# A change to a kernel

A Trainium2 kernel in raw Bass. Each change is traced through the code before it is run; then its result is given, and at the end why.

## The inputs

The reference program's inputs, by name, type and shape:

~~~text
x: float32 [1250, 512]
src: int32 [20000]
dst: int32 [20000]
edge_attr_4: float32 [20000, 4]
edge_attr_8: float32 [20000, 8]
L0_gnn_Wq: float32 [512, 512]
L0_gnn_Wk: float32 [512, 512]
L0_gnn_Wv: float32 [512, 512]
L0_gnn_Wo: float32 [512, 512]
L0_gnn_ln1_g: float32 [512]
L0_gnn_ln1_b: float32 [512]
L0_gnn_ln2_g: float32 [512]
L0_gnn_ln2_b: float32 [512]
L0_gnn_W1: float32 [512, 256]
L0_gnn_b1: float32 [256]
L0_gnn_W2: float32 [256, 512]
L0_gnn_b2: float32 [512]
L0_ffn_gate_w: float32 [8, 512]
L0_ffn_gate_b: float32 [8]
L0_ffn_w1: float32 [8, 512, 2048]
L0_ffn_b1: float32 [8, 2048]
L0_ffn_w2: float32 [8, 2048, 512]
L0_ffn_b2: float32 [8, 512]
L1_gnn_W_up0: float32 [128, 128]
L1_gnn_W_up1: float32 [128, 128]
L1_gnn_W_mlp1: float32 [8, 64]
L1_gnn_W_mlp2: float32 [64, 64]
L1_gnn_W_mlp3: float32 [64, 64]
L1_gnn_W_mlp4: float32 [64, 512]
L1_gnn_W_out0: float32 [256, 128]
L1_gnn_W_out1: float32 [256, 128]
L1_ffn_Wr_sp: float32 [512, 8]
L1_ffn_br_sp: float32 [8]
L1_ffn_Wr_fq: float32 [512, 8]
L1_ffn_br_fq: float32 [8]
L1_ffn_Ws1: float32 [512, 256]
L1_ffn_bs1: float32 [256]
L1_ffn_Ws2: float32 [256, 512]
L1_ffn_bs2: float32 [512]
L1_ffn_W1_sp: float32 [8, 512, 256]
L1_ffn_b1_sp: float32 [8, 256]
L1_ffn_W2_sp: float32 [8, 256, 512]
L1_ffn_b2_sp: float32 [8, 512]
L1_ffn_W1_fq: float32 [8, 512, 256]
L1_ffn_b1_fq: float32 [8, 256]
L1_ffn_W2_fq: float32 [8, 256, 512]
L1_ffn_b2_fq: float32 [8, 512]
~~~

## The kernel

This version passes the check below. Parts that the changes do not touch are left out, as marked.

~~~python
import math
from contextlib import ExitStack
import concourse.bass as bass
from concourse import mybir
F32 = mybir.dt.float32
F16 = mybir.dt.float16
F32R = mybir.dt.float32r
I32 = mybir.dt.int32
U32 = mybir.dt.uint32
ALU = mybir.AluOpType
ACT = mybir.ActivationFunctionType
X_AXIS = mybir.AxisListType.X
NODES, DIM, EDGES = 1250, 512, 20000
P = 125
TILES = NODES // P
KC = DIM // 128
HEADS, DK = 8, 64
# ... lines 18 to 46 left out
def gnn_moe_gnn_moe(nc, I, out):
    top = ExitStack()
# ... lines 49 to 52 left out
    def tile_in(stack):
        return lambda name, shape, dt=F32: stack.enter_context(nc.sbuf_tensor(fresh(name), shape, dt))
# ... lines 55 to 57 left out
    def sems_in(stack):
        def allocate(*names):
            handles = [nc.alloc_semaphore(name=fresh(n)) for n in names]
            stack.callback(finished.extend, handles)
            return handles
        return allocate
# ... lines 64 to 78 left out
    with top:
        sb = tile_in(top)
        X = sb("X", [P, TILES, DIM])
        ident = sb("ident", [128, 128])
        ones = sb("ones", [128, 128])
        before = sb("before", [128, 128])
        earlier = sb("earlier", [128, 128])
# ... lines 86 to 89 left out
        def order_edges(pos, recs):
            with ExitStack() as st:
                sb, pb = tile_in(st), bank_in(st)
                loaded, consts, routed, rows_ready, totals, filled, fill_ready = sems_in(st)(
# ... lines 94 to 102 left out
                base, grp, gI, start = (sb("base", [P, TILES]), sb("grp", [P, TILES]),
                                        sb("gI", [P, TILES], I32), sb("start", [P, TILES]))
# ... lines 105 to 109 left out
                with nc.Block() as block:
                    @block.sync
                    def _(sp):
                        sp.dma_start(srcI[:], I["src"].rearrange("(p c) -> p c", p=P)).then_inc(loaded, 16)
                        sp.dma_start(dstI[:], I["dst"].rearrange("(p c) -> p c", p=P)).then_inc(loaded, 16)
# ... lines 115 to 187 left out
        def layer_norm(src, dst, gain=None, shift=None, add_to=None, turned_to=None, chunks=None, pool_work=None):
            with ExitStack() as st:
                sb = tile_in(st)
                stats_done, root_done, steps, params, applied = sems_in(st)(
# ... lines 192 to 197 left out
                pe_part, act_part = turning(st, dst, turned_to, chunks, applied) if turned_to is not None else (None, None)
                with nc.Block() as block:
# ... lines 200 to 209 left out
                    def _(dve):
# ... lines 211 to 219 left out
                        if gain is None:
                            for t in range(TILES):
                                nc.vector.tensor_scalar(dst[:, t, :], src[:, t, :], mv[:, t, 0:1], rstd[:, t:t + 1],
                                                        ALU.subtract, ALU.mult).then_inc(applied, 1)
                        else:
                            dve.wait_ge(params, 32)
                            for t in range(TILES):
                                step(nc.vector.scalar_tensor_tensor(out=dst[:, t, :], in0=src[:, t, :], scalar=mv[:, t, 0:1],
                                                                    in1=gainB[:], op0=ALU.subtract, op1=ALU.mult))
                                nc.vector.scalar_tensor_tensor(out=dst[:, t, :], in0=dst[:, t, :], scalar=rstd[:, t:t + 1],
                                                               in1=shiftB[:], op0=ALU.mult, op1=ALU.add).then_inc(applied, 1)
                        if add_to is not None:
                            for t in range(TILES):
                                dve.wait_ge(applied, t + 1)
                                nc.vector.tensor_tensor(add_to[:, t, :], dst[:, t, :], add_to[:, t, :], ALU.add)
                    @block.scalar
                    def _(act):
                        act.wait_ge(stats_done, 1)
                        nc.scalar.activation(root[:], mv[:, :, 1], ACT.Sqrt, bias=tiny[:P, :]).then_inc(root_done, 1)
                        if act_part is not None:
                            act_part(act)
        def turning(stack, src, dst, chunks, ready=None):
            chunks = chunks or [lambda t, k=k: src[:, t, 128 * k:128 * (k + 1)] for k in range(KC)]
            ps = bank_in(stack)("ps", [128, 4, 512])
            turned, moved = sems_in(stack)("turned", "moved")
            n = len(chunks)
            def pe_part(pe):
                for t in range(TILES):
                    if ready is not None:
                        pe.wait_ge(ready, t + 1)
                    if t >= 4:
                        pe.wait_ge(moved, t - 3)
                    for k in range(n):
                        last = nc.tensor.transpose(ps[:, t % 4, P * k:P * (k + 1)], chunks[k](t), ident[:P, :P])
                    last.then_inc(turned, 1)
            def act_part(act):
                for t in range(TILES):
                    act.wait_ge(turned, t + 1)
                    nc.scalar.activation(dst[:, :, P * t:P * (t + 1)],
# ... lines 259 to 270 stand in the diff
            scattered = sems_in(stack)("rec_scattered0", "rec_scattered1")
            pos_st = [tile_in(stack)(f"pos_st{b}", [P, COLS], I32) for b in range(2)]
            rec_st = [tile_in(stack)(f"rec_st{b}", [P, COLS, REC]) for b in range(2)]
            def columns(pool, c, b, first):
                m = 2 * c + b
                if not first:
                    pool.wait_ge(scattered[b], 16 * COLS * c)
                    pool.sem_inc(tick, 1)
                nc.gpsimd.tensor_copy(pos_st[b][:], pos[:, bass.ds(m * COLS, COLS)]).then_inc(staged, 1)
                nc.gpsimd.tensor_copy(rec_st[b][:], recs[:, bass.ds(m * COLS, COLS), :]).then_inc(staged, 1)
                pool.wait_ge(staged, 2 * (m + 1))
                pool.sem_inc(tick, 1)
                for k in range(COLS):
                    pool.indirect_dma_start(
                        out=rec_dram, out_offset=bass.IndirectOffsetOnAxis(ap=pos_st[b][:, k:k + 1], axis=0),
                        in_=rec_st[b][:, k, :], in_offset=None).then_inc(scattered[b], 16)
            def part(first, end):
                def program(pool):
                    start = first
# ... lines 290 to 293 left out
                    with pool.Fori(start, end) as c:
# ... lines 295 to 301 left out
        def qkv(HT, KT, V, pool_work):
            with ExitStack() as st:
                sb, pb = tile_in(st), bank_in(st)
                wload, done, moved, upper_moved, v_moved, q_stored = sems_in(st)(
# ... lines 306 to 316 left out
                with nc.Block() as block:
                    @block.sync
                    def _(sp):
                        for i, name in enumerate(("L0_gnn_Wq", "L0_gnn_Wk", "L0_gnn_Wv")):
                            sp.dma_start(W[i][:], I[name].rearrange("(k p) n -> p k n", p=128)).then_inc(wload, 16)
                        for j in range(KC):
                            sp.wait_ge(moved, (j + 1) * len(CHUNKS))
                            for half in range(2):
                                sp.dma_start(q_dram[:, 2 * j + half, :], QT[DK * half:DK * (half + 1), j, :]).then_inc(q_stored, 16)
# ... lines 326 to 344 left out
                    def _(act):
                        for n, job in enumerate(jobs):
                            act.wait_ge(done, n + 1)
                            which, j, c0, cn = job
                            if which == 0:
                                nc.scalar.activation(QT[:, j, c0:c0 + cn], ps[:, n % 8, 0:cn], ACT.Copy,
                                                     scale=1.0 / math.sqrt(DK)).then_inc(moved, 1)
# ... lines 352 to 356 left out
                            else:
                                nc.scalar.activation(V[:, j, :], ps[:P, n % 8, :], ACT.Copy).then_inc(v_moved, 1)
# ... lines 359 to 369 left out
        def count_edges(LA, has):
            with ExitStack() as st:
                sb, pb = tile_in(st), bank_in(st)
                RECS = sb("recs_in", [128, GROUPS, EPP, REC])
                loaded, cols, hot, counted, added, cleared, zeroed = sems_in(st)(
# ... lines 375 to 379 left out
                with nc.Block() as block:
# ... lines 381 to 392 left out
                    def _(dve):
                        def add_counts(block, g, par):
# ... lines 395 to 397 left out
                            nc.vector.tensor_tensor(acc, acc, ps[:P, par, 0:NODES], ALU.add).then_inc(added, 1)
                        nc.vector.memset(ps[:, 1, 0:NODES], 0.0).then_inc(added, 1)
                        nc.vector.memset(LA[:], 0.0).then_inc(cleared, 1)
# ... lines 401 to 417 left out
                    def _(pe):
                        pe.sem_inc(counted, RING)
# ... lines 420 to 430 left out
            with ExitStack() as st:
                sb = tile_in(st)
                least, logs, done = sems_in(st)("counts_floored", "logs_ready", "log_steps")
                low, lg = sb("low", [P, 2, NODES]), sb("lg", [P, 2, NODES])
                with nc.Block() as block:
                    @block.vector
                    def _(dve):
                        step = Chain(dve, done)
                        for t in range(TILES):
                            step(nc.vector.tensor_reduce(has[:, t:t + 1], LA[:, t, :], X_AXIS, ALU.max))
                        step(nc.vector.tensor_scalar(has[:], has[:], 0.5, None, ALU.is_ge))
                        nc.vector.tensor_scalar(low[:, 0, :], LA[:, 0, :], 2.0 ** -60, None, ALU.max).then_inc(least, 1)
                        for t in range(TILES):
                            if t + 1 < TILES:
                                nc.vector.tensor_scalar(low[:, (t + 1) % 2, :], LA[:, t + 1, :], 2.0 ** -60, None,
                                                        ALU.max).then_inc(least, 1)
                            dve.wait_ge(logs, t + 1)
                            step(nc.vector.tensor_scalar(LA[:, t, :], lg[:, t % 2, :], 1.0, 2.5e28, ALU.add, ALU.mult))
                            step(nc.vector.tensor_tensor(LA[:, t, :], LA[:, t, :], lg[:, t % 2, :], ALU.min))
                    @block.scalar
                    def _(act):
                        for t in range(TILES):
                            act.wait_ge(least, t + 1)
# ... lines 454 to 481 stand in the diff
                        def stage(i, par):
                            sp.wait_ge(upper_ready, 2 * i + 1)
# ... lines 484 to 498 stand in the diff
                        pool.sem_inc(tiles_scored, 2)
                        with pool.Fori(0, TILES // 2) as r:
                            for par in range(2):
                                i = 2 * r + par
                                pool.wait_ge(q_loaded, 32 * (i + 1))
                                pool.wait_ge(tiles_scored, i + 1)
                                pool.sem_inc(tick, 1)
                                nc.gpsimd.tensor_copy(QS[par][:, 0, :, 0:P], QF[:]).then_inc(upper_ready, 1)
                                pool.wait_ge(upper_ready, 2 * (i + 1))
# ... lines 508 to 510 left out
                                pool.sem_inc(q_split[par], 1)
                    @block.tensor
                    def _(pe):
                        def scores(par, h, pairs):
                            if h == 0:
                                pe.wait_ge(q_split[par], pairs)
                            for c0, cn in CHUNKS:
                                for part in range(2):
                                    last = nc.tensor.matmul(score_ps[:P, c0:c0 + cn], QS[par][:, part, h, 0:P],
                                                            KT[:, h, c0:c0 + cn], start=part == 0, stop=part == 1)
                            last.then_inc(scored, 1)
                            if h == HEADS - 1:
                                pe.wait_ge(scored, HEADS * (2 * pairs - 1 + par))
                                pe.sem_inc(tiles_scored, 1)
                        def turn(h):
                            for s in range(TILES):
                                last = nc.tensor.transpose(turn_ps[:P, 128 * s:128 * s + P],
# ... lines 528 to 568 stand in the diff
                            nc.vector.tensor_scalar(mx[:, par, h:h + 1], mx[:, par, h:h + 1], -1.0, None,
# ... lines 570 to 605 stand in the diff
                            act.wait_ge(shifted, n + 1)
                            nc.scalar.activation(S[:, h % 2, :], S[:, h % 2, :], ACT.Exp, bias=mx[:, par, h:h + 1],
# ... lines 608 to 630 stand in the diff
                loaded, done, moved = sems_in(st)("w_loaded", "product_done", "product_moved")
                W = sb("Wnm", [128, k_chunks, DIM])
                ps = pb("ps", [128, 4, 512])
                biasB = sb("biasB", [P, DIM]) if bias is not None else None
                with nc.Block() as block:
                    if pool_work is not None:
                        block.gpsimd(pool_work)
                    @block.sync
                    def _(sp):
                        sp.dma_start(W[:], weights.rearrange("(k p) n -> p k n", p=128)).then_inc(loaded, 16)
# ... lines 641 to 653 left out
                    def _(dve):
# ... lines 655 to 657 left out
                        for t in range(TILES):
                            dve.wait_ge(done, t + 1)
                            nc.vector.tensor_tensor(dst[:, t, :], ps[:P, t % 4, :], add[:, t, :], ALU.add).then_inc(moved, 1)
                            n += 1
                            if bias is not None:
                                dve.wait_ge(moved, n)
                                nc.vector.tensor_tensor(dst[:, t, :], dst[:, t, :], biasB[:], ALU.add).then_inc(moved, 1)
                                n += 1
        def feature_major_layer(srcT, weights, bias, dstT, m_chunks, function, sync_work=None, pool_work=None):
            with ExitStack() as st:
                sb, pb = tile_in(st), bank_in(st)
                loaded, turned, bias_ready, done, moved = sems_in(st)(
# ... lines 670 to 674 left out
                with nc.Block() as block:
# ... lines 676 to 684 left out
                    def _(pe):
                        pe.wait_ge(loaded, 32)
                        nc.tensor.transpose(ps[:, 3, 0:m_chunks], braw[:], ident[:m_chunks, :m_chunks]).then_inc(turned, 1)
# ... lines 688 to 697 left out
                    def _(act):
                        act.wait_ge(turned, 1)
                        nc.scalar.activation(bT[:], ps[:, 3, 0:m_chunks], ACT.Copy).then_inc(bias_ready, 1)
# ... lines 701 to 705 left out
        def gate(srcT, weights, weights_are_rows, bias, probs, best, bestI):
# ... lines 707 to 709 left out
            with ExitStack() as st:
                sb, pb = tile_in(st), bank_in(st)
                loaded, turned, w_ready, done, logits_in, exped, steps = sems_in(st)(
# ... lines 713 to 719 left out
                with nc.Block() as block:
# ... lines 721 to 744 left out
                    def _(act):
                        if weights_are_rows:
                            act.wait_ge(turned, 1)
                            nc.scalar.activation(W[:], ps[:, 1, 0:KC * EXPERTS].rearrange("p (k e) -> p k e", k=KC),
                                                 ACT.Copy).then_inc(w_ready, 1)
# ... lines 750 to 772 left out
        def place_choices(best, bestI, weight, slot_in, slot_out, sync_work):
            SPLIT = 32
            with ExitStack() as st:
                sb, pb = tile_in(st), bank_in(st)
                steps, numbered, w8_ready, turned, first_out, rows_in, compared, ranked = sems_in(st)(
                    "place_steps", "nodes_numbered", "w8_ready", "turned", "first_out", "rows_in", "compared", "ranked")
                zeroed, upper_in, lower_in = sems_in(st)("zeroed", "upper_in", "lower_in")
# ... lines 780 to 793 left out
                with nc.Block() as block:
# ... lines 795 to 800 left out
                    def _(dve):
# ... lines 802 to 816 left out
                        dve.sem_inc(w8_ready, 1)
# ... lines 818 to 824 left out
                        for n in range(2 * TILES):
# ... lines 826 to 838 left out
                            dve.sem_inc(compared, 1)
# ... lines 840 to 913 left out
        def experts0(first):
            with ExitStack() as st:
# ... lines 916 to 933 left out
                with nc.Block() as block:
# ... lines 935 to 971 left out
                    def _(pe):
# ... lines 973 to 1021 left out
                        PAIRS = EXPERTS // 2
# ... lines 1023 to 1132 left out
        def messages(MSG):
            HID = 64
            with ExitStack() as st:
# ... lines 1136 to 1159 left out
                with nc.Block() as block:
# ... lines 1161 to 1290 left out
                    def _(dve):
# ... lines 1292 to 1326 left out
                        with dve.Fori(0, GROUPS // 2) as r:
                            for par in range(2):
# ... lines 1329 to 1335 left out
                                for t in range(EPP):
# ... lines 1337 to 1347 left out
                                    nc.vector.scalar_tensor_tensor(out=dot[:, t % 2, 1, :], in0=s[:, 2, :], scalar=y[:, 2:3],
                                                                   in1=dot[:, t % 2, 0, :], op0=ALU.mult, op1=ALU.add).then_inc(dots, 1)
# ... lines 1350 to 1352 left out
                                    nc.vector.scalar_tensor_tensor(out=dot[:, t % 2, 2, :], in0=s[:, 3, :], scalar=y[:, 3:4],
                                                                   in1=dot[:, t % 2, 1, :], op0=ALU.mult, op1=ALU.add).then_inc(dots, 1)
                                    nc.vector.tensor_tensor(pr[:, 1:4, :], w[:, 2:3, :].to_broadcast([128, 3, MUL]), s[:, 1:4, :], ALU.mult)
                                    dve.wait_ge(dots, n + 3)
                                    nc.vector.tensor_tensor(pr[:, 5, :], w[:, 3, :], dot[:, t % 2, 2, :], ALU.mult).then_inc(products, 1)
# ... lines 1358 to 1362 left out
        def mix_out(MSG):
            with ExitStack() as st:
                sb, pb = tile_in(st), bank_in(st)
                loaded, turned, moved, done, added = sems_in(st)("w_loaded", "turned", "turned_moved", "mixed", "added")
# ... lines 1367 to 1369 left out
                with nc.Block() as block:
# ... lines 1371 to 1374 left out
                    pairs = [((0, 7), 0)] + [((4 + i, 1 + i), 2) for i in range(3)]
# ... lines 1376 to 1399 left out
                    def _(act):
                        for t in range(TILES):
                            if t >= 2:
                                act.wait_ge(done, t - 1)
                            for half in range(2):
                                act.wait_ge(turned, 2 * t + half + 1)
                                nc.scalar.activation(mT[:, t % 2, 4 * half:4 * half + 4, :],
                                                     turn_ps[:, 2 * (t % 2) + half, 0:4 * P].rearrange("p (c n) -> p c n", c=4),
                                                     ACT.Copy).then_inc(moved, 1)
                    @block.vector
                    def _(dve):
                        scale = 1 / (math.sqrt(2 * MUL) * 10.0)
                        for t in range(TILES):
                            dve.wait_ge(done, t + 1)
                            xs, xv = X[:, t, 0:MUL], X[:, t, MUL:DIM].rearrange("p (v m) -> p m v", m=3)
                            nc.vector.scalar_tensor_tensor(out=xs, in0=ps[:P, t % 2, 0:MUL], scalar=scale, in1=xs,
                                                           op0=ALU.mult, op1=ALU.add).then_inc(added, 1)
                            nc.vector.scalar_tensor_tensor(out=xv, in0=ps[:P, t % 2, MUL:DIM].rearrange("p (m v) -> p m v", m=3),
                                                           scalar=scale, in1=xv, op0=ALU.mult, op1=ALU.add).then_inc(added, 1)
        def place_nodes(chosen, slots, expertI):
            with ExitStack() as st:
                sb, pb = tile_in(st), bank_in(st)
                steps, oh_ready, totals = sems_in(st)("place_steps", "one_hots_ready", "totals_ready")
# ... lines 1423 to 1429 left out
                with nc.Block() as block:
                    @block.vector
                    def _(dve):
                        step = Chain(dve, steps)
                        step(nc.vector.tensor_copy(idxF[:], chosen))
                        nc.vector.tensor_tensor(oh[:], count[:P, 0:EXPERTS].unsqueeze(1).to_broadcast(wide),
                                                idxF[:].unsqueeze(2).to_broadcast(wide), ALU.is_equal).then_inc(oh_ready, 1)
# ... lines 1437 to 1463 left out
        def experts1(expertI):
# ... lines 1465 to 1467 left out
            with ExitStack() as st:
                sb, pb = tile_in(st), bank_in(st)
                loaded = sems_in(st)(*[f"unit_loaded{u}" for u in range(UNITS)])
                stored = sems_in(st)(*[f"unit_stored{u}" for u in range(UNITS)])
                b_loaded, b_turned, b_ready, x_turned, x_moved, hid_done, hid_moved, y_done, y_moved, y_free, tick = sems_in(st)(
# ... lines 1473 to 1482 left out
                with nc.Block() as block:
# ... lines 1484 to 1487 left out
                    def _(sp):
# ... lines 1489 to 1492 left out
                        sp.sem_inc(y_moved, UNITS)
                        with sp.Fori(0, ITERS) as r:
                            for u in range(UNITS):
# ... lines 1496 to 1498 left out
                                sp.sem_inc(tick, 1)
                                sp.dma_start(xe[u][:], xin1[bank][bass.ds((2 * r + u // 2) * LANES, LANES), :]).then_inc(loaded[u], 16)
# ... lines 1501 to 1507 left out
                    def _(pool):
                        with pool.Fori(0, ITERS) as r:
                            for u in range(UNITS):
                                pool.wait_ge(y_moved, UNITS * (r + 1) + u + 1)
                                pool.sem_inc(tick, 1)
# ... lines 1513 to 1515 left out
                                pool.sem_inc(y_free, 1)
                    @block.tensor
                    def _(pe):
                        pe.wait_ge(b_loaded, 32)
                        nb = 2 * EXPERTS * FC
                        nc.tensor.transpose(y_ps[:, 0, 0:nb], b1raw[:], ident[:nb, :nb]).then_inc(b_turned, 1)
# ... lines 1522 to 1556 left out
                    def _(act):
                        act.wait_ge(b_turned, 1)
                        nc.scalar.activation(b1T[:], y_ps[:, 0, 0:2 * EXPERTS * FC].rearrange("p (e m) -> p e m", m=FC),
                                             ACT.Copy).then_inc(b_ready, 1)
                        act.wait_ge(b_ready, 1)
                        with act.Fori(0, ITERS) as r:
                            for s in range(UNITS + 1):
                                if s < UNITS:
# ... lines 1565 to 1568 left out
                                    nc.scalar.activation(xT[:, s % 2, :, :], turn_ps[:, s % 2, :].rearrange("p (k n) -> p k n", k=KC),
                                                         ACT.Copy).then_inc(x_moved, 1)
                                if s >= 1:
# ... lines 1572 to 1577 left out
                                    for m in range(FC):
                                        nc.scalar.activation(hid[:, u % 2, m, :], hid_ps[:, u % 2, 128 * m:128 * (m + 1)], ACT.Gelu,
                                                             bias=b1T[:, bass.ds(e + EXPERTS * (u % 2), 1), m:m + 1].rearrange("p a b -> p (a b)")
                                                             ).then_inc(hid_moved, 1)
                    @block.vector
                    def _(dve):
                        dve.sem_inc(y_free, UNITS)
                        with dve.Fori(0, ITERS) as r:
                            for u in range(UNITS):
                                dve.wait_ge(y_done, UNITS * r + u + 1)
                                dve.wait_ge(y_free, UNITS * r + u + 1)
# ... lines 1589 to 1595 stand in the diff
                with ExitStack() as early:
                    sb2 = tile_in(early)
                    pos, recs = sb2("pos", [P, ECOLS], I32), sb2("recs", [P, ECOLS, REC])
                    order_edges(pos, recs)
                    records = record_scatter(early, pos, recs)
                    HT = sb2("HT", [128, KC, NODES])
                    layer_norm(X, X, turned_to=HT, pool_work=records(0, 3))
# ... lines 1603 to 1617 stand in the diff
                node_major_product(hT, I["L0_gnn_W2"], 2, R, bias=I["L0_gnn_b2"], add=R)
                layer_norm(R, R, I["L0_gnn_ln2_g"], I["L0_gnn_ln2_b"], add_to=X)
        recycle()
        with ExitStack() as moe:
            sb1 = tile_in(moe)
            best, bestI = sb1("best", [P, TILES, 8]), sb1("bestI", [P, TILES, 8], U32)
            weight = sb1("weight", [P, TILES, 2])
            slot_in, slot_out = sb1("slot_in", [P, TILES, 2], I32), sb1("slot_out", [P, TILES, 2], I32)
            weights_of_first, load_first_weights = first_weights(moe)
            with ExitStack() as routing:
                sb2 = tile_in(routing)
                N, NT, probs = sb2("N", [P, TILES, DIM]), sb2("NT", [128, KC, NODES]), sb2("probs", [P, TILES, EXPERTS])
# ... lines 1630 to 1636 left out
        with ExitStack() as graph:
            sb1 = tile_in(graph)
            with ExitStack() as up:
                sb2 = tile_in(up)
                N, NT = sb2("N", [P, TILES, DIM]), sb2("NT", [128, KC, NODES])
                layer_norm(X, N, turned_to=NT, chunks=[lambda t: N[:, t, 0:MUL]] + [lambda t, m=m: N[:, t, MUL + m:DIM:3] for m in range(3)])
                mix_up(NT)
            MSG = sb1("MSG", [P, TILES, 2 * DIM])
            messages(MSG)
            mix_out(MSG)
        with ExitStack() as ffn:
            sb1 = tile_in(ffn)
# ... lines 1649 to 1653 left out
            with ExitStack() as routing:
                sb2 = tile_in(routing)
                N, NT, hT = sb2("N", [P, TILES, DIM]), sb2("NT", [128, KC, NODES]), sb2("hT", [128, 2, NODES])
# ... lines 1657 to 1689 left out
~~~

## The check

Each version is built for the chip and then run in the instruction-level simulator with its race detector on. The run must end, and the outputs must be finite and agree with the reference within bounds. A version can fail by a data race, a semaphore race, a deadlock, NaN or inf, wrong values, a read of memory that it has not written, or a refusal by the build. The simulator fills memory that was never written with NaN and refuses most reads of bytes that still belong to an earlier tile.

## Change 1, to the kernel above

~~~diff
--- before.py
+++ after.py
@@ -259,12 +259,6 @@
                                          ps[:, t % 4, 0:n * P].rearrange("p (k c) -> p k c", k=n),
                                          ACT.Copy).then_inc(moved, 1)
             return pe_part, act_part
-        def transpose_all(src, dst):
-            with ExitStack() as st:
-                pe_part, act_part = turning(st, src, dst, None)
-                with nc.Block() as block:
-                    block.tensor(pe_part)
-                    block.scalar(act_part)
         def record_scatter(stack, pos, recs):
             COLS = 4
             staged, tick = sems_in(stack)("rec_staged", "tick")
@@ -454,28 +448,32 @@
                             if t >= 2:
                                 act.wait_ge(done, TILES + 1 + 2 * (t - 1))
                             nc.scalar.activation(lg[:, t % 2, :], low[:, t % 2, :], ACT.Ln).then_inc(logs, 1)
-        def attend(KT, V, LA, has, A):
+        def attend(KT, V, LA, has, T):
             with ExitStack() as st:
                 sb, pb = tile_in(st), bank_in(st)
-                staged = sems_in(st)("tile_staged0", "tile_staged1")
                 scored, masked, shifted, probs_ready, turned, copied, valued, inverse, normed, tick = sems_in(st)(
                     "scored", "masked", "shifted", "probs_ready", "probs_turned", "turned_copied",
-                    "head_valued", "inverse_steps", "tile_normed", "tick")
+                    "pair_valued", "inverse_steps", "tile_normed", "tick")
+                spread, lifted = sems_in(st)("inverse_spread", "values_lifted")
                 QF = sb("QF", [128, HEADS, P])
                 QS = [sb(f"QS{par}", [128, 2, HEADS, 128], F32R) for par in range(2)]
                 q_loaded, upper_ready, tiles_scored = sems_in(st)("q_loaded", "q_upper_ready", "tiles_scored")
                 q_split = sems_in(st)("q_split0", "q_split1")
-                logs = [sb(f"logs{par}", [P, NODES]) for par in range(2)]
                 S = sb("S", [P, 2, NODES])
-                PT = sb("PT", [P, 2, TILES, P])
+                PT = sb("PT", [P, 4, TILES, P])
                 mx, z, rz = sb("mx", [P, 2, HEADS]), sb("z", [P, 2, HEADS]), sb("rz", [P, HEADS])
+                rz_wide = sb("rz_wide", [P, HEADS, DK])
                 score_ps, turn_ps, out_ps = pb("score_ps", [128, 1536]), pb("turn_ps", [128, 1536]), pb("out_ps", [128, 2, 512])
                 HALF = 4
-                def pair(r, step, last):
+                PAIRS = HEADS // 2
+                def two_tiles(r, step, first, last):
                     for par in range(2):
                         for h in range(HEADS):
                             after = 2 * HEADS - 1 - (HEADS * par + h) if last else 2
-                            step(r, par, h, after)
+                            earlier = HEADS * par + h if first else 3
+                            step(r, par, h, earlier, after)
+                def pairs_before(r, par, h):
+                    return HEADS * r + PAIRS * par + (h - 1) // 2 if h % 2 else HEADS * r + PAIRS * par + (h - 2) // 2
                 with nc.Block() as block:
                     @block.sync
                     def _(sp):
@@ -484,15 +482,11 @@
                             sp.sem_inc(tick, 1)
                             for half in range(2):
                                 sp.dma_start(QF[DK * half:DK * (half + 1)], q_dram[:, :, bass.ds(i * P, P)]).then_inc(q_loaded, 16)
-                            sp.dma_start(logs[par][:], LA[:, bass.ds(i, 1), :].rearrange("p a n -> p (a n)")
-                                         ).then_inc(staged[par], 16)
                         sp.sem_inc(upper_ready, 1)
                         for par in range(2):
                             stage(par, par)
                         with sp.Fori(0, TILES // 2 - 1) as r:
                             for par in range(2):
-                                sp.wait_ge(masked, HEADS * (2 * r + par + 1))
-                                sp.sem_inc(tick, 1)
                                 stage(2 * r + 2 + par, par)
                     @block.gpsimd
                     def _(pool):
@@ -528,41 +522,62 @@
                                                            S[:, h % 2, P * s:P * (s + 1)], ident[:P, :P])
                                 if s in (HALF - 1, TILES - 1):
                                     last.then_inc(turned, 1)
-                        def step(r, par, h, after):
-                            n = 2 * HEADS * r + HEADS * par + h
+                        def values(par, q, part):
+                            for s in range(TILES // 2 * part, TILES // 2 * (part + 1)):
+                                for half in range(2):
+                                    last = nc.tensor.matmul(out_ps[DK * half:DK * (half + 1), par, P * q:P * (q + 1)],
+                                                            V[:, s, DK * (2 * q + half):DK * (2 * q + half + 1)],
+                                                            PT[:, (2 * q + half) % 4, s, :],
+                                                            start=s == 0, stop=s == TILES - 1)
+                            if part == 1:
+                                last.then_inc(valued, 1)
+                        def spread_inverse(par, tiles):
+                            pe.wait_ge(inverse, 2 * tiles)
+                            for q in range(PAIRS):
+                                last = nc.tensor.matmul(out_ps[:, 1 - par, P * q:P * (q + 1)],
+                                                        rz_wide[:, 2 * q:2 * q + 2, :].rearrange("p h c -> p (h c)"),
+                                                        ident[:P, :P], start=True, stop=True)
+                            last.then_inc(spread, 1)
+                        def step(r, par, h, earlier, after):
+                            i = 2 * r + par
+                            n = HEADS * i + h
                             if after >= 2:
                                 pe.wait_ge(masked, n + 2)
                                 ahead = (HEADS * par + h + 2) // HEADS
                                 scores(ahead % 2, (h + 2) % HEADS, r + 1 + ahead // 2)
-                            pe.wait_ge(copied, 2 * (n + 1))
+                            if earlier >= 2:
+                                if h % 2 == 0:
+                                    pe.wait_ge(copied, 2 * n)
+                                if h == 2:
+                                    pe.wait_ge(normed, i + 1)
+                                values(par if h >= 2 else 1 - par, (h // 2 - 1) % PAIRS, h % 2)
+                                if h == 1:
+                                    spread_inverse(1 - par, i)
                             if after >= 1:
+                                pe.wait_ge(copied, 2 * (n + 1))
                                 pe.wait_ge(probs_ready, n + 2)
                                 turn((h + 1) % HEADS)
-                            if h == 0:
-                                pe.wait_ge(normed, 2 * r + par + 1)
-                            for s in range(TILES):
-                                last = nc.tensor.matmul(out_ps[:P, par, DK * h:DK * (h + 1)], PT[:, h % 2, s, :],
-                                                        V[:, s, DK * h:DK * (h + 1)], start=s == 0, stop=s == TILES - 1)
-                            last.then_inc(valued, 1)
-                        pe.sem_inc(normed, 2)
-                        pe.sem_inc(valued, 1)
+                        pe.sem_inc(normed, 1)
                         scores(0, 0, 1)
                         pe.wait_ge(masked, 1)
                         scores(0, 1, 1)
                         pe.wait_ge(probs_ready, 1)
                         turn(0)
-                        with pe.Fori(0, TILES // 2 - 1) as r:
-                            pair(r, step, False)
-                        pair(TILES // 2 - 1, step, True)
+                        two_tiles(0, step, True, False)
+                        with pe.Fori(1, TILES // 2 - 1) as r:
+                            two_tiles(r, step, False, False)
+                        two_tiles(TILES // 2 - 1, step, False, True)
+                        pe.wait_ge(copied, 2 * HEADS * TILES)
+                        for part in range(2):
+                            values(1, PAIRS - 1, part)
+                        spread_inverse(1, TILES)
                     @block.vector
                     def _(dve):
                         def mask(n, par, h, pairs):
-                            if h == 0:
-                                dve.wait_ge(staged[par], 16 * pairs)
                             dve.wait_ge(scored, n + 1)
                             dve.sem_inc(tick, 1)
                             nc.vector.tensor_tensor_reduce(
-                                out=S[:, h % 2, :], in0=score_ps[:P, 0:NODES], in1=logs[par][:],
+                                out=S[:, h % 2, :], in0=score_ps[:P, 0:NODES], in1=LA[:, 2 * pairs - 2 + par, :],
                                 scale=1.0, scalar=-3e38, op0=ALU.add, op1=ALU.max,
                                 accum_out=mx[:, par, h:h + 1]).then_inc(masked, 1)
                             dve.wait_ge(masked, n + 1)
@@ -570,36 +585,41 @@
                                                     ALU.mult).then_inc(shifted, 1)
                         def copy(n, h):
                             dve.wait_ge(turned, 2 * n + 1)
-                            nc.vector.tensor_copy(PT[:, h % 2, 0:HALF, :],
+                            nc.vector.tensor_copy(PT[:, h % 4, 0:HALF, :],
                                                   turn_ps[:P, 0:HALF * 128].rearrange("p (s c) -> p s c", c=128)[:, :, 0:P]
                                                   ).then_inc(copied, 1)
-                        def step(r, par, h, after):
+                        def normalise(i, par):
+                            dve.wait_ge(spread, i + 1)
+                            dve.wait_ge(lifted, i + 1)
+                            dve.sem_inc(tick, 1)
+                            nc.vector.tensor_tensor(T[:, :, P * i:P * (i + 1)], T[:, :, P * i:P * (i + 1)],
+                                                    out_ps[:, 1 - par, 0:PAIRS * P].rearrange("p (q c) -> p q c", q=PAIRS),
+                                                    ALU.mult).then_inc(normed, 1)
+                        def step(r, par, h, earlier, after):
                             i = 2 * r + par
                             n = HEADS * i + h
                             if after >= 2:
                                 dve.wait_ge(turned, 2 * (n + 1))
                                 ahead = (HEADS * par + h + 2) // HEADS
                                 mask(n + 2, ahead % 2, (h + 2) % HEADS, r + 1 + ahead // 2)
+                            if h == 1 and earlier >= 2:
+                                normalise(i - 1, 1 - par)
                             if after >= 1:
-                                dve.wait_ge(valued, n + 1)
+                                if earlier >= 3:
+                                    dve.wait_ge(valued, pairs_before(r, par, h))
                                 copy(n + 1, h + 1)
                             if h == HEADS - 1:
                                 dve.wait_ge(probs_ready, n + 1)
                                 nc.vector.reciprocal(rz[:], z[:, par, :]).then_inc(inverse, 1)
                                 dve.wait_ge(inverse, 2 * i + 1)
-                                nc.vector.tensor_scalar(rz[:], rz[:], has[:, bass.ds(i, 1)], None, ALU.mult).then_inc(inverse, 1)
-                                dve.wait_ge(inverse, 2 * i + 2)
-                                dve.wait_ge(valued, n + 2)
-                                nc.vector.tensor_tensor(
-                                    A[:, bass.ds(i, 1), :].rearrange("p a (h c) -> p (a h) c", c=DK),
-                                    out_ps[:P, par, :].rearrange("p (h c) -> p h c", c=DK),
-                                    rz[:].unsqueeze(2).to_broadcast([P, HEADS, DK]), ALU.mult).then_inc(normed, 1)
+                                nc.vector.tensor_scalar(rz_wide[:], rz[:].unsqueeze(2).to_broadcast([P, HEADS, DK]),
+                                                        has[:, i:i + 1], None, ALU.mult).then_inc(inverse, 1)
                         mask(0, 0, 0, 1)
                         mask(1, 0, 1, 1)
                         copy(0, 0)
-                        with dve.Fori(0, TILES // 2 - 1) as r:
-                            pair(r, step, False)
-                        pair(TILES // 2 - 1, step, True)
+                        for r in range(TILES // 2):
+                            two_tiles(r, step, r == 0, r == TILES // 2 - 1)
+                        normalise(TILES - 1, 1)
                     @block.scalar
                     def _(act):
                         def exp(n, par, h):
@@ -608,23 +628,33 @@
                                                  accum_out=z[:, par, h:h + 1]).then_inc(probs_ready, 1)
                         def copy(n, h):
                             act.wait_ge(turned, 2 * (n + 1))
-                            nc.scalar.activation(PT[:, h % 2, HALF:TILES, :],
+                            nc.scalar.activation(PT[:, h % 4, HALF:TILES, :],
                                                  turn_ps[:P, HALF * 128:TILES * 128].rearrange("p (s c) -> p s c", c=128)[:, :, 0:P],
                                                  ACT.Copy).then_inc(copied, 1)
-                        def step(r, par, h, after):
+                        def lift(i, par):
+                            act.wait_ge(valued, PAIRS * (i + 1))
+                            nc.scalar.activation(T[:, :, bass.ds(i * P, P)],
+                                                 out_ps[:, par, 0:PAIRS * P].rearrange("p (q c) -> p q c", q=PAIRS),
+                                                 ACT.Copy).then_inc(lifted, 1)
+                        def step(r, par, h, earlier, after):
                             n = 2 * HEADS * r + HEADS * par + h
-                            if after >= 1:
-                                act.wait_ge(valued, n + 1)
-                                copy(n + 1, h + 1)
+                            if h == 1 and earlier >= 2:
+                                lift(2 * r + par - 1, 1 - par)
                             if after >= 2:
                                 ahead = (HEADS * par + h + 2) // HEADS
                                 exp(n + 2, ahead % 2, (h + 2) % HEADS)
+                            if after >= 1:
+                                if earlier >= 3:
+                                    act.wait_ge(valued, pairs_before(r, par, h))
+                                copy(n + 1, h + 1)
                         exp(0, 0, 0)
                         exp(1, 0, 1)
                         copy(0, 0)
-                        with act.Fori(0, TILES // 2 - 1) as r:
-                            pair(r, step, False)
-                        pair(TILES // 2 - 1, step, True)
+                        two_tiles(0, step, True, False)
+                        with act.Fori(1, TILES // 2 - 1) as r:
+                            two_tiles(r, step, False, False)
+                        two_tiles(TILES // 2 - 1, step, False, True)
+                        lift(TILES - 1, 1)
         def node_major_product(srcT, weights, k_chunks, dst, bias=None, add=None, pool_work=None):
             with ExitStack() as st:
                 sb, pb = tile_in(st), bank_in(st)
@@ -1589,7 +1619,7 @@
                                 nc.vector.tensor_tensor(ye[u][:], y_ps[:, u % 2, :], b2B[u][:], ALU.add).then_inc(y_moved, 1)
         whole_x = I["x"].rearrange("(t p) d -> p t d", p=P)
         with ExitStack() as outer:
-            A = tile_in(outer)("A", [P, TILES, DIM])
+            T = tile_in(outer)("T", [128, KC, NODES])
             with ExitStack() as attention:
                 sb1 = tile_in(attention)
                 KT, V = sb1("KT", [128, HEADS, NODES], F32R), sb1("V", [P, TILES, DIM])
@@ -1603,15 +1633,14 @@
                     qkv(HT, KT, V, records(3, ECOLS // 8))
                 LA, has = sb1("LA", [P, TILES, NODES]), sb1("has", [P, TILES])
                 count_edges(LA, has)
-                attend(KT, V, LA, has, A)
+                attend(KT, V, LA, has, T)
             with ExitStack() as post:
                 sb1 = tile_in(post)
                 (x_loaded,) = sems_in(post)("x_loaded")
                 def reload_x(sp):
                     sp.dma_start(X[:], whole_x).then_inc(x_loaded, 16)
                     sp.wait_ge(x_loaded, 16)
-                T, R, hT = sb1("T", [128, KC, NODES]), sb1("R", [P, TILES, DIM]), sb1("hT", [128, 2, NODES])
-                transpose_all(A, T)
+                R, hT = sb1("R", [P, TILES, DIM]), sb1("hT", [128, 2, NODES])
                 node_major_product(T, I["L0_gnn_Wo"], KC, R, add=X)
                 layer_norm(R, R, I["L0_gnn_ln1_g"], I["L0_gnn_ln1_b"], turned_to=T)
                 feature_major_layer(T, I["L0_gnn_W1"], I["L0_gnn_b1"], hT, 2, ACT.Relu, sync_work=reload_x)
~~~

### Trace

1. Hunks in order.
 - `transpose_all` is deleted.
 - `attend` takes `T` for `A`. `staged` and `logs` go. `PT` has four slots. `rz_wide`, `spread` and `lifted` are new, and `pair` becomes `two_tiles`.
 - sync loses the log DMA and a `masked` wait.
 - PE gains `values` (transposed product, two halves) and `spread_inverse`. The bumps become `normed` 1 and `valued` none.
 - DVE reads `LA` directly, is unrolled, and gains `normalise`.
 - ACT gains `lift`, and its exp now precedes its copy.
 - The outer scope allocates `T`, and post no longer does.

2. Space, in bytes per partition. `logs` frees 10000, `PT` adds 10000, `rz_wide` adds 2048, and `T` (20000) replaces `A` (20480): net +1568. Printed live tiles during `attend`:
 - X 20480, four constants 2048, T 20000, KT 40000, V 20480, LA 50000, has 40
 - QF 4000, QS 16384, S 10000, PT 20000, mx/z/rz 160, rz_wide 2048

 The sum is 205640 against about 212992, leaving 7352 for the constants of lines 86 to 89, which are left out. PSUM is 3+3+2 banks, unchanged.

3. Is the transposed product the right one? `out_ps[DK*half:..., par, P*q:...]` takes lhsT `V[:, s, 64 columns]` (K=125, M=64) and rhs `PT[:, slot, s, :]` (N=125), giving feature by node. Feature 128q+64·half+d lands on partition 64·half+d of chunk q. `lift` copies that to `T[:, q, P*i+p]`, the layout `turning` produced. Output starts are partitions 0 and 64, legal column-tile starts, and 500 columns stay within one bank. V and PT are both F32. `spread_inverse` gives sum over k of rz_wide[k,m]·ident[k,n] = rz_wide[n,m], so each head's inverse stands on its own 64 partitions, multiplied by `has` as before.

4. Do the two interleaved accumulation groups clear each other? Halves 0 and 1 alternate within one bank. The Trainium skill's PSUM page says a start clears the bits over the bank times the quadrants written. Half 0 covers quadrants 0-1 and half 1 covers 2-3, so they are independent. Pair q+1 starts in the bank only after part 1 of pair q, and earlier columns keep their data. Between parts 0 and 1 of one pair only other banks are written, because `spread_inverse` follows part 1 and targets bank `1 - par`. The split is sound.

5. PT slots. `copy(n+1, h+1)` overwrites head n-3. For h odd, pair (n-3)/2 must be finished: valued ≥ 4i+(h-1)/2. For h even: 4i+(h-2)/2. `pairs_before` gives exactly these: n=3 waits 1, n=8 waits 3, n=9 waits 4. For n≤2 the slots 1 to 3 are fresh, and `earlier >= 3` skips the wait. Reads: at even h, `pe.wait_ge(copied, 2 * n)` covers heads n-2 and n-1. Could DVE run ahead and fill that count for ACT? Its copy of head n needs turn n, which needs copied 2n, so it cannot.

6. Bank life of `out_ps`. In tile i at h=1 PE ends pair 3 of tile i-1 in bank 1-par, then spreads into bank par. Bank par was last used by tile i-2. `lift(i-2)` read it, `normalise(i-2)` waits for `lifted`, and PE passed `normed` ≥ i in tile i-1 at h=2. At h=2 PE waits `normed` ≥ i+1, the start value 1 plus i normalisations, so `normalise(i-1)` has finished reading bank par before `values(par, 0, 0)`. At i=0 the bump alone meets 1, and DVE's first increment cannot occur before tile 1. In the tail, spread writes bank 0 while `lift(9,1)` reads bank 1; `normalise(9,1)` waits spread 10 and lifted 10. No collision remains.

7. rz_wide. Its writer for tile i runs at h=7, and PE waits inverse 2i at the next tile's h=1. The next overwrite follows `dve.wait_ge(spread, i)` in `normalise(i-1)`. `rz` is reused only after that too. `z` for parity par is rewritten by exp of tile i+2, behind masks that follow `wait_ge(inverse, 2i+1)`. Closed.

8. Can the waits cycle?
 - First trip: PE runs scores 0, 1 and turn 0. Step 0 needs masked 2, runs scores 2, then copied 2, probs 2, turn 1. DVE step 0 needs turned 2, masks 2, then copies 1. ACT step 0 does exp 2 (shifted 3), then copy 1.
 - Step 3: PE needs masked 5 from DVE step 2, then valued becomes 1, copied 8, probs 5, turn 4. DVE step 3 masks 5, waits valued 1, then turned 9.
 - Step h=1, i=1 (n=9): PE needs masked 11 (step 8), gives valued 4, then needs inverse 2 (step 7), gives spread 1, and needs copied 20 (copy 9, step 8). ACT first lifts on valued 4. DVE masks 11, then normalises on both. PE step h=2 needs masked 12, issued before `normalise`, then normed 2.
 - Does exp(n+2) before copy(n+1) on ACT block anything? Scores n+2 in PE step n depend on copy n at most, never copy n+1.
 - Last: step 78 turns head 79 and step 79 has after=0. The tail waits copied 160, which copies of step 78 supply, then inverse 20 from step 79. No cycle found.

9. Removed waits on sync. `masked` guarded the `logs` buffers only. QF reuse is guarded by `sp.wait_ge(upper_ready, 2 * i + 1)`: the starting 1 and two per tile, the second producer being in lines 508 to 510, which are left out. The printed copy alone reaches 2i+2 and pool waits for it, so the balance sits there unchanged. `q_loaded` increments of two tiles do not overlap, since stage i+1 follows consumption of tile i. QS is guarded by `tiles_scored`.

10. LA index `2 * pairs - 2 + par`: pairs=1 gives 0 and 1, r=4 gives 8 and 9. DVE is now a Python loop, so `has[:, i:i+1]` and `P*i` are plain integers. LA was written in earlier blocks. `tensor_tensor_reduce` and `normalise` each take one PSUM input, which VectorE allows.

11. Loop ends: `Fori(1, 4)` covers r=1..3, with 0 and 4 unrolled. `earlier` is an integer everywhere; it shadows the outer `earlier` tensor only where that is unused. For r=0, i=0 the h=0 and h=1 values and lift are skipped; at i=1 `earlier` is 8 or more.

12. Post: `node_major_product(T, ...)` reads all of T, written by ten lifts of 125 columns over 128 partitions. R and hT fit in freed space.

13. Weighing: no fault was found. The riskiest new access is reuse of `out_ps` bank par for the spread inverse and then for the next tile's values, and `pe.wait_ge(normed, i + 1)` with `dve.wait_ge(lifted, i + 1)` closes it. The version should pass, with residual doubt over the left-out lines and builder rules for the half-height outputs.

Verdict before the run: it passes the check (chance of passing: 86 in 100).

### Result

The version passed the check. It also gave the right result on a Trainium2 chip.

## Why change 1 passed

A near version was refused by the build:

~~~text
AssertionError: ran out of SBUF while allocating tensor PT (dt.float32[125, 4, 10, 125]); need 20000B, have 16752B (base=212592, top=229344)
  line 1720, in kernel: gnn_moe_gnn_moe(nc, args, out)
  line 1639, in gnn_moe_gnn_moe: attend(KT, V, LA, has, T)
  line 465, in attend: PT = sb("PT", [P, 4, TILES, P])
  line 54, in <lambda>: return lambda name, shape, dt=F32: stack.enter_context(nc.sbuf_tensor(fresh(name), shape, dt))
~~~

From that version to this one (the hunks that bear on the fault; 4 others are left out):

~~~diff
--- before.py
+++ after.py
@@ -452,14 +452,12 @@
             with ExitStack() as st:
                 sb, pb = tile_in(st), bank_in(st)
-                staged = sems_in(st)("tile_staged0", "tile_staged1")
                 scored, masked, shifted, probs_ready, turned, copied, valued, inverse, normed, tick = sems_in(st)(
                     "scored", "masked", "shifted", "probs_ready", "probs_turned", "turned_copied",
                     "pair_valued", "inverse_steps", "tile_normed", "tick")
-                (spread,) = sems_in(st)("inverse_spread")
+                spread, lifted = sems_in(st)("inverse_spread", "values_lifted")
                 QF = sb("QF", [128, HEADS, P])
                 QS = [sb(f"QS{par}", [128, 2, HEADS, 128], F32R) for par in range(2)]
                 q_loaded, upper_ready, tiles_scored = sems_in(st)("q_loaded", "q_upper_ready", "tiles_scored")
                 q_split = sems_in(st)("q_split0", "q_split1")
-                logs = [sb(f"logs{par}", [P, NODES]) for par in range(2)]
                 S = sb("S", [P, 2, NODES])
                 PT = sb("PT", [P, 4, TILES, P])
@@ -485,6 +483,4 @@
                             for half in range(2):
                                 sp.dma_start(QF[DK * half:DK * (half + 1)], q_dram[:, :, bass.ds(i * P, P)]).then_inc(q_loaded, 16)
-                            sp.dma_start(logs[par][:], LA[:, bass.ds(i, 1), :].rearrange("p a n -> p (a n)")
-                                         ).then_inc(staged[par], 16)
                         sp.sem_inc(upper_ready, 1)
                         for par in range(2):
@@ -581,10 +575,8 @@
                     def _(dve):
                         def mask(n, par, h, pairs):
-                            if h == 0:
-                                dve.wait_ge(staged[par], 16 * pairs)
                             dve.wait_ge(scored, n + 1)
                             dve.sem_inc(tick, 1)
                             nc.vector.tensor_tensor_reduce(
-                                out=S[:, h % 2, :], in0=score_ps[:P, 0:NODES], in1=logs[par][:],
+                                out=S[:, h % 2, :], in0=score_ps[:P, 0:NODES], in1=LA[:, 2 * pairs - 2 + par, :],
                                 scale=1.0, scalar=-3e38, op0=ALU.add, op1=ALU.max,
                                 accum_out=mx[:, par, h:h + 1]).then_inc(masked, 1)
@@ -599,8 +591,7 @@
                         def normalise(i, par):
                             dve.wait_ge(spread, i + 1)
-                            dve.wait_ge(valued, PAIRS * (i + 1))
+                            dve.wait_ge(lifted, i + 1)
                             dve.sem_inc(tick, 1)
-                            nc.vector.tensor_tensor(T[:, :, bass.ds(i * P, P)],
-                                                    out_ps[:, par, 0:PAIRS * P].rearrange("p (q c) -> p q c", q=PAIRS),
+                            nc.vector.tensor_tensor(T[:, :, P * i:P * (i + 1)], T[:, :, P * i:P * (i + 1)],
                                                     out_ps[:, 1 - par, 0:PAIRS * P].rearrange("p (q c) -> p q c", q=PAIRS),
                                                     ALU.mult).then_inc(normed, 1)
~~~

SBUF space was the tightest place. `PT = sb("PT", [P, 4, TILES, P])` grows from 10000 to 20000 bytes per partition and `rz_wide` adds 2048. The near version kept `logs = [sb(f"logs{par}", [P, NODES]) for par in range(2)]`, 2 × 5000 bytes, allocated before `PT`. Its message gives base 212592 and top 229344, so 16752 bytes remained for 20000.

Dropping `logs` moves the base to about 202,500. `PT` then ends at about 222,600, mx, z and rz (160) at about 222,700, and `rz_wide` at about 224,800, which leaves about 4,600 by the printed shapes. The rule, from the message, is that each allocation must fit below top.

The removal is sound because `mask` now reads `in1=LA[:, 2 * pairs - 2 + par, :]`, bytes already in SBUF, so the log DMA and its `staged` wait have no work left.

The near version's `normalise` also read two inputs from `out_ps`. The Trainium skill's PSUM page says that VectorE reads the second such input as zeros, without an error. The build stopped before that (not run). Here one input is `T`, filled from the values behind `dve.wait_ge(lifted, i + 1)`, and the other is the spread inverse in `out_ps`.

The trace in hindsight. The forecast was right. Step 2 decided the space question, and steps 6 and 10 closed the new PSUM traffic. Only step 7 slips, by one in its index: after the write for tile i, PE waits for `inverse` 2i + 2 at the next tile's h=1 (`spread_inverse(1 - par, i)` runs there with i one higher), and the next overwrite follows `dve.wait_ge(spread, i + 1)` in `normalise(i)`. Its conclusion holds. Recounted: the net growth is −10000 + 10000 + 2048 − 480 = 1568, and the printed tiles sum to 205640.

Step 2 left the constants of the left-out lines open. The printed tiles before `PT`, with `logs`, make 193432; the message's base is 212592, so 19160 is unprinted: likely the 16384 reserve plus 2776. That fits inside the 7352 that step 2 left over.

Step 9 relied partly on left-out lines for the second `upper_ready` increment. The pass settles that doubt in the simulator, and the correct chip result settles the doubt about half-height outputs for this kernel.

To carry over. When a change deepens a large SBUF buffer, sum the live tiles in bytes and check which staging copies must go to make room. For data then combined from PSUM, check that the VectorE instruction takes only one tensor input from there.
